# A change to a kernel

A Trainium2 kernel in raw Bass. Each change is traced through the code before it is run; then its result is given, and at the end why.

## The inputs

The reference program's inputs, by name, type and shape:

~~~text
L0_attn_x: float32 [2, 1024, 128]
L0_attn_wq: float32 [128, 128]
L0_attn_bq: float32 [128]
L0_attn_wk: float32 [128, 128]
L0_attn_bk: float32 [128]
L0_attn_wv: float32 [128, 128]
L0_attn_bv: float32 [128]
L0_attn_wo: float32 [128, 128]
L0_attn_bo: float32 [128]
L0_ffn_w1_w: float32 [512, 128]
L0_ffn_w1_s: float32 [512]
L0_ffn_w2_w: float32 [512, 128]
L0_ffn_w2_s: float32 [512]
L0_ffn_h1_w: float32 [512, 512]
L0_ffn_h1_s: float32 [512]
L0_ffn_h2_w: float32 [512, 512]
L0_ffn_h2_s: float32 [512]
L0_ffn_w3_w: float32 [128, 512]
L0_ffn_w3_s: float32 [128]
~~~

## The kernel

This version passes the check below. Lines that stand in the diff are not repeated here, as marked.

~~~python
from contextlib import ExitStack
import concourse.bass as bass
from concourse import mybir
ALU = mybir.AluOpType
ACT = mybir.ActivationFunctionType
AX = mybir.AxisListType
F32 = mybir.dt.float32
BF16 = mybir.dt.bfloat16
P = 128
B, L, D = 2, 1024, 128
H, DH = 16, 8
HID = 512
TOK = B * L
SCALE = 1.0 / H ** 0.5
EPS = 1e-5
C = 512
NC_ = TOK // C
HG = 4
NG = H // HG
G_ALL = B * NG
QC = L // C
U_ALL = G_ALL * QC
KT = L // P
PARTS = 3
ROWS = DH * PARTS * PARTS
# ... lines 26 to 44 stand in the diff
    with ExitStack() as ctx:
        def sb(name, shape, dt=F32):
            return ctx.enter_context(nc.sbuf_tensor(name, shape, dt))
        def sem(name):
            return ctx.enter_context(nc.semaphore(name))
        xT_sb = sb("xT_sb", [P, TOK])
        xres = sb("xres", [P, TOK // P, D])
        wq_sb, wk_sb, wv_sb = (sb(f"w{n}_sb", [P, D]) for n in "qkv")
        wo_sb = sb("wo_sb", [P, NG, D])
        w1_sb, w2_sb = sb("w1_sb", [P, HID]), sb("w2_sb", [P, HID])
        h1_sb, h2_sb = sb("h1_sb", [P, MT, HID]), sb("h2_sb", [P, MT, HID])
        w3_sb = sb("w3_sb", [P, MT, D])
        bq_sb, bk_sb = sb("bq_sb", [P, 1]), sb("bk_sb", [P, 1])
        bv_bc, bo_bc, s3_bc = (sb(n, [P, D]) for n in ("bv_bc", "bo_bc", "s3_bc"))
        s_sb = {n: sb(f"{n}_sb", [P, MT]) for n in ("w1s", "w2s", "h1s", "h2s")}
        ident, ident_bf = sb("ident", [P, P]), sb("ident_bf", [P, P], BF16)
        qk = sb("qk", [P, 4 * HG * L], BF16)
        qx = qk[:, 0:2 * HG * L].rearrange("p (s c h t) -> p s c h t", s=2, c=QC, h=HG)
        kx = qk[:, 2 * HG * L:4 * HG * L].rearrange("p (s h t) -> p s h t", s=2, h=HG)
        attn = sb("attn", [P, U_ALL, C])
        hid = [qk[:, :].bitcast(F32).rearrange("p (m t) -> p m t", m=MT),
               attn[:, :, :].rearrange("p u c -> p (u c)").rearrange("p (m t) -> p m t", m=MT)]
        proj = sb("proj", [P, len(JOBS), C])
        prt = sb("prt", [P, 2 * PARTS * TOK], BF16)
        part = {n: prt[:, a * PARTS * TOK:(a + 1) * PARTS * TOK].rearrange("p (i t) -> p i t", i=PARTS)
                for a, n in enumerate("qk")}
        later = prt[:, :].bitcast(F32)
        den = [proj[:, :, :], later[:, 0:8 * C].rearrange("p (u c) -> p u c", c=C)]
        x1T = later[:, 8 * C:12 * C]
        den_c = [sb(f"den_c{n}", [P, 16 * k]) for n, k in enumerate((8, 6, 1, 1))]
        v_sb = sb("v_sb", [P, G_ALL, KT, HG * DH])
        v_pad = sb("v_pad", [P, 2, KT, HG, 32])
        probs = sb("probs", [P, 2, HG, C])
        negmax = sb("negmax", [P, 2, TURNS])
        zeros = sb("zeros", [P, TURNS])
        mrest = sb("mrest", [P, TURNS])
        mpart = sb("mpart", [P, 2, P // TURNS, TURNS], BF16)
        mT = sb("mT", [P, 2, P], BF16)
        x1 = sb("x1", [P, TOK // P, D])
        gate = sb("gate", [P, 2, C])
        z = sb("z", [P, 2, TILES, D])
        stats, mv = sb("stats", [P, TILES, 6]), sb("mv", [P, 2, TILES, 2])
        veps, rstd, power = sb("veps", [P, TILES]), sb("rstd", [P, 2, TILES]), sb("power", [P, TILES])
# ... lines 88 to 94 stand in the diff
        ident_ready = sem("ident_ready")
        job_done = sem("job_done")
        v_proj = sem("v_proj")
        proj_ready = sem("proj_ready")
        split_act = sem("split_act")
# ... lines 100 to 107 stand in the diff
        msplit_step = sem("msplit_step")
        max_split = sem("max_split")
        max_turned = sem("max_turned")
        max_copied = sem("max_copied")
        mrow_in = [sem(f"mrow_in{s}") for s in range(2)]
        scores = sem("scores")
        exp_done = sem("exp_done")
        pv_done = sem("pv_done")
        unit_out = sem("unit_out")
        den_set = [sem(f"den_set{b}") for b in range(B)]
        DEN = [(0, 0, 8), (1, 0, 6), (1, 6, 7), (1, 7, 8)]
        den_in = [sem(f"den_in{n}") for n in range(len(DEN))]
        den_ready = sem("den_ready")
        den_out = sem("den_out")
        den_back = [sem(f"den_back{n}") for n in range(len(DEN))]
        xres_ready = sem("xres_ready")
        w3_ready = sem("w3_ready")
        chunk_normed = sem("chunk_normed")
        wo_done = sem("wo_done")
        z_ready = sem("z_ready")
        stats_ready = sem("stats_ready")
        var_ready = sem("var_ready")
        pow_step = sem("pow_step")
        rstd_ready = sem("rstd_ready")
        x1_ready = sem("x1_ready")
        x1_turned = sem("x1_turned")
        x1T_ready = sem("x1T_ready")
        gate_mm = sem("gate_mm")
        act_tile = sem("act_tile")
        h0_ready = sem("h0_ready")
        gelu_mm = sem("gelu_mm")
        w3_done = sem("w3_done")
        out_ready = sem("out_ready")
        out_in = sem("out_in")
        block = ctx.enter_context(nc.Block())
# ... lines 143 to 191 stand in the diff
            store_k(1)
# ... lines 193 to 199 stand in the diff
                if not last:
                    sp.wait_ge(scores, i * (STEPS * HG) + STEPS * HG // 2)
                    load_rows(i * 2 + 2, 0)
                load_max(i, 3)
                if not last:
                    load_max(i, 4)
                    sp.wait_ge(scores, i * (STEPS * HG) + STEPS * HG)
# ... lines 207 to 212 stand in the diff
                                (in_ffn, w3_sb[:], w3T.rearrange("(k p) o -> p k o", p=P)),
                                (in_ffn, s3_bc[:], w3s.partition_broadcast(P)),
                                (in_ffn, s_sb["w1s"][:], w1s), (in_ffn, s_sb["w2s"][:], w2s),
                                (in_ffn, s_sb["h1s"][:], h1s), (in_ffn, s_sb["h2s"][:], h2s)):
                sp.dma_start(dst, src).then_inc(n, 16)
            units(ITERS - 1, True)
            def gather(n):
                b, u0, u1 = DEN[n]
                sp.wait_ge(unit_out, b * 8 + u1)
                for j in range(HG):
                    row = attn[32 * j + DH:32 * j + DH + 1, b * 8 + u0:b * 8 + u1, :]
                    sp.dma_start(den_c[n][32 * j:32 * j + 32, :],
                                 row.rearrange("o u c -> o (u c)").rearrange("o (x y) -> o x y", x=32))\
                      .then_inc(den_in[n], 16)
            def spread(n):
                b, u0, u1 = DEN[n]
                sp.wait_ge(den_ready, n + 1)
                dram = den_dram[:, (b * 8 + u0) * C:(b * 8 + u1) * C]
                sp.dma_start(dram.rearrange("j (x y) -> j x y", x=32), den_c[n][:, :]).then_inc(den_out, 16)
                sp.wait_ge(den_out, 16 * n + 16)
                sp.wait_ge(den_set[b], 1)
                for j in range(HG):
                    sp.dma_start(den[b][32 * j:32 * j + DH, u0:u1, :].rearrange("p u c -> p (u c)"),
                                 dram[j].partition_broadcast(DH)).then_inc(den_back[n], 16)
            gather(0)
            spread(0)
            gather(1)
            spread(1)
            gather(2)
# ... lines 242 to 278 stand in the diff
                        exps(i, k + 1, (0, 1))
                    if k % KT == KT - 1:
                        act.wait_ge(pv_done, i * STEPS + k + 1)
                        nc.scalar.activation(attn_flat[:, bass.ds(i * (PER * C) + k // KT * C, C)],
# ... lines 283 to 310 stand in the diff
        @block.gpsimd
        def _(pool):
            nc.gpsimd.memset(kx[64:MROWS, :, :, :], 1.0).then_inc(ones_set, 1)
            pool.wait_ge(ones_set, 1)
            nc.gpsimd.memset(wo_sb[:], 0.0).then_inc(ones_set, 1)
            nc.gpsimd.memset(ident[:], 1.0).then_inc(ident_ready, 1)
            pool.wait_ge(ident_ready, 1)
            nc.gpsimd.affine_select(out=ident[:], in_=ident[:], compare_op=ALU.is_equal, fill=0.0, base=0,
                                    pattern=[[-1, P]], channel_multiplier=1).then_inc(ident_ready, 1)
            pool.wait_ge(ident_ready, 2)
            nc.gpsimd.tensor_copy(ident_bf[:], ident[:]).then_inc(ident_ready, 1)
            nc.gpsimd.memset(power[:], -0.5).then_inc(ones_set, 1)
            nc.gpsimd.memset(v_pad[:], 1.0).then_inc(ones_set, 1)
            nc.gpsimd.memset(mpart[:], 0.0).then_inc(ones_set, 1)
            nc.gpsimd.memset(zeros[:], 0.0).then_inc(ones_set, 1)
            pool.wait_ge(ones_set, 6)
            def stage_v(g, slot):
                nc.gpsimd.tensor_copy(
                    v_pad[:, slot, :, :, 0:DH],
                    v_sb[:, :, :, :].rearrange("p g k (h d) -> p (g k) h d", h=HG)[:, bass.ds(g * KT, KT), :, :]
                ).then_inc(v_staged, 1)
            def split(n):
# ... lines 333 to 339 stand in the diff
                nc.gpsimd.tensor_copy(part[name][:, 1, at], proj[:, n, :]).then_inc(split_pool, 1)
                pool.wait_ge(split_pool, done + 2)
                nc.gpsimd.tensor_tensor(part[name][:, 2, at], proj[:, n, :], part[name][:, 1, at],
                                        ALU.subtract).then_inc(split_pool, 1)
            def split_max(i, w):
                m, parts = negmax[:, w % 2, :], mpart[:, w % 2, :, :]
                done = i * (3 * PER) + 3 * w
                pool.wait_ge(max_taken, i * (PER * TURNS) + w * TURNS + TURNS)
                nc.gpsimd.tensor_tensor(parts[:, 0, :], m, zeros[:], ALU.add).then_inc(msplit_step, 1)
                pool.wait_ge(msplit_step, done + 1)
                nc.gpsimd.tensor_tensor(mrest[:], m, parts[:, 0, :], ALU.subtract).then_inc(msplit_step, 1)
                pool.wait_ge(msplit_step, done + 2)
                nc.gpsimd.tensor_tensor(parts[:, 1, :], mrest[:], zeros[:], ALU.add)\
                  .then_inc(msplit_step, 1)
                pool.wait_ge(msplit_step, done + 3)
                nc.gpsimd.tensor_tensor(parts[:, 2, :], mrest[:], parts[:, 1, :], ALU.subtract)\
                  .then_inc(max_split, 1)
            split(4)
            split(5)
            pool.wait_ge(v_ready, 2)
            stage_v(0, 0)
            stage_v(1, 1)
            split_max(0, 0)
            split(6)
            split(7)
            pool.wait_ge(v_ready, NC_)
            def units(i, last):
                split_max(i, 1)
                split_max(i, 2)
                if not last:
                    pool.wait_ge(pv_done, i * STEPS + STEPS // 2)
                    stage_v(i * 2 + 2, 0)
                split_max(i, 3)
                if not last:
                    split_max(i, 4)
                    pool.wait_ge(pv_done, i * STEPS + STEPS)
# ... lines 376 to 385 stand in the diff
            nc.gpsimd.tensor_tensor(xres[:], xres[:], bo_bc[:, :].unsqueeze(1).broadcast_to([P, TOK // P, D]),
                                    ALU.add).then_inc(xres_ready, 1)
            pool.wait_ge(in_ffn, 160)
# ... lines 389 to 413 stand in the diff
                split(n)
            dve.wait_ge(in_v, 32)
            for c in range(NC_):
                dve.wait_ge(v_proj, c + 1)
                b, k0 = c // (NC_ // B), (c % (NC_ // B)) * TILES
                nc.vector.tensor_tensor(
                    v_sb[:, b * NG:(b + 1) * NG, k0:k0 + TILES, :],
                    ps[:, MAX_BANK + c, :].rearrange("p (t g e) -> p g t e", t=TILES, g=NG),
                    bv_bc[:, :].rearrange("p (g e) -> p g e", g=NG).unsqueeze(2)
                    .broadcast_to([P, NG, TILES, HG * DH]),
                    ALU.add).then_inc(v_ready, 1)
            def turn(i, t):
                dve.wait_ge(max_scores, i * (PER * TURNS) + t + 1)
                if t % TURNS == 0 and t >= 2 * TURNS:
                    dve.wait_ge(max_split, i * PER + t // TURNS - 1)
                bank = MAX_BANK + 2 * (t % 2)
# ... lines 430 to 448 stand in the diff
            def invert(n):
                dve.wait_ge(den_in[n], 64)
                nc.vector.reciprocal(den_c[n][:], den_c[n][:]).then_inc(den_ready, 1)
            def norm(c):
                b, qc = c // QC, c % QC
                if c == 0:
                    dve.wait_ge(den_back[0], 64)
                if c == QC:
                    dve.wait_ge(den_back[1], 64)
                for g in range(NG):
                    u = g * QC + qc
                    if b == B - 1 and g == NG - 1:
                        dve.wait_ge(den_back[2 + qc], 64)
                    ins = nc.vector.tensor_tensor(attn[:, b * 8 + u, :], attn[:, b * 8 + u, :],
# ... lines 463 to 481 stand in the diff
            def gated(c):
                for m in range(MT):
# ... lines 484 to 490 stand in the diff
                dve.wait_ge(wo_done, c + 1)
# ... lines 492 to 498 stand in the diff
            invert(1)
            invert(2)
            invert(3)
            first(0)
            dve.wait_ge(in_ffn, 160)
            for c in range(1, NC_):
                if c + 1 < NC_:
                    norm(c + 1)
# ... lines 507 to 525 stand in the diff
                                 xT_sb[:, c * C:(c + 1) * C], start=True, stop=True).then_inc(job_done, 1)
                if n == 3:
                    pe.wait_ge(in_v, 32)
                    for c in range(NC_):
                        pe.wait_ge(in_x[c], 16)
                        for t in range(TILES):
                            ins = nc.tensor.matmul(ps[:, MAX_BANK + c, t * P:(t + 1) * P],
                                                   xT_sb[:, c * C + t * P:c * C + (t + 1) * P], wv_sb[:],
                                                   start=True, stop=True)
                        ins.then_inc(v_proj, 1)
            def turn(i, t, half):
                slot, qc, h, q = t // (QC * TURNS) % 2, t // TURNS % QC, t % TURNS // QT, t % QT
# ... lines 538 to 545 stand in the diff
                if half == 1:
# ... lines 547 to 563 stand in the diff
                w, kt = k // KT, k % KT
                if kt == 0 and w % QC == 0:
                    pe.wait_ge(v_staged, i * (PER // QC) + w // QC + 1)
                pe.wait_ge(exp_done, i * (STEPS * HG) + k * HG + HG)
                for h in range(HG):
                    ins = nc.tensor.matmul(ps[32 * h:32 * h + 32, PV_BANK, :], v_pad[:, w // QC, kt, h, :],
                                           probs[:, k % 2, h, :], start=(kt == 0), stop=(kt == KT - 1),
                                           tile_position=(0, 32 * h))
                ins.then_inc(pv_done, 1)
            pe.wait_ge(v_ready, NC_)
            for t in range(TURNS + LEAD):
                turn(0, t, 0)
                turn(0, t, 1)
            pe.wait_ge(proj_ready, len(JOBS))
            pe.wait_ge(ident_ready, 3)
            turn_max(0, 0)
            for h in range(HG):
                score(0, 0, h)
            def units(i, last):
# ... lines 583 to 602 stand in the diff
                        turn_max(i, k // KT + 1)
            with pe.Fori(0, ITERS - 1) as i:
                units(i, False)
            units(ITERS - 1, True)
            def out_proj(c):
                b, qc = c // QC, c % QC
                pe.wait_ge(chunk_normed, c + 1)
# ... lines 610 to 672 stand in the diff
def kernel(L0_attn_x, L0_attn_wq, L0_attn_bq, L0_attn_wk, L0_attn_bk, L0_attn_wv, L0_attn_bv,
           L0_attn_wo, L0_attn_bo, L0_ffn_w1_w, L0_ffn_w1_s, L0_ffn_w2_w, L0_ffn_w2_s,
           L0_ffn_h1_w, L0_ffn_h1_s, L0_ffn_h2_w, L0_ffn_h2_s, L0_ffn_w3_w, L0_ffn_w3_s):
    import numpy as np
    import concourse.bacc as bacc
    from concourse.bass_utils import run_bass_kernel_spmd
    def columns(v, n):
        return np.ascontiguousarray(np.asarray(v).reshape(n, -1).T)
    def turned(w):
        return np.ascontiguousarray(np.asarray(w).T)
    x = np.ascontiguousarray(np.asarray(L0_attn_x).reshape(TOK, D))
    arrays = {
        "xT": turned(x), "x": x,
        "wqT": turned(L0_attn_wq), "wkT": turned(L0_attn_wk), "wvT": turned(L0_attn_wv),
        "woT": turned(L0_attn_wo),
        "bq": columns(L0_attn_bq, 1), "bk": columns(L0_attn_bk, 1),
        "bv": np.ascontiguousarray(L0_attn_bv), "bo": np.ascontiguousarray(L0_attn_bo),
        "w1T": turned(L0_ffn_w1_w), "w2T": turned(L0_ffn_w2_w),
        "h1T": turned(L0_ffn_h1_w), "h2T": turned(L0_ffn_h2_w), "w3T": turned(L0_ffn_w3_w),
        "w1s": columns(L0_ffn_w1_s, MT), "w2s": columns(L0_ffn_w2_s, MT),
        "h1s": columns(L0_ffn_h1_s, MT), "h2s": columns(L0_ffn_h2_s, MT),
        "w3s": np.ascontiguousarray(L0_ffn_w3_s),
    }
    nc = bacc.Bacc("TRN2", target_bir_lowering=False, num_devices=1)
    args = {n: nc.dram_tensor(f"in_{n}", a.shape, F32, kind="ExternalInput").ap() for n, a in arrays.items()}
    k_dram = nc.dram_tensor("parts_k", (PARTS, DH, G_ALL, HG, L), BF16, kind="Internal").ap()
    q_dram = nc.dram_tensor("parts_q", (PARTS, DH, QC, G_ALL, HG, C), BF16, kind="Internal").ap()
    den_dram = nc.dram_tensor("den", (HG, U_ALL * C), F32, kind="Internal").ap()
    out = nc.dram_tensor("out", (TOK, D), F32, kind="ExternalOutput").ap()
    build(nc, k_dram=k_dram, q_dram=q_dram, den_dram=den_dram, out=out, **args)
    r = run_bass_kernel_spmd(nc, [{f"in_{n}": a for n, a in arrays.items()}], core_ids=[0])
    return r.results[0]["out"].reshape(B, L, D)
~~~

## The check

Each version is built for the chip and then run in the instruction-level simulator with its race detector on. The run must end, and the outputs must be finite and agree with the reference within bounds. A version can fail by a data race, a semaphore race, a deadlock, NaN or inf, wrong values, a read of memory that it has not written, or a refusal by the build. The simulator fills memory that was never written with NaN and refuses most reads of bytes that still belong to an earlier tile.

## Change 1, to the kernel above

~~~diff
--- before.py
+++ after.py
@@ -26,19 +26,21 @@
 MROWS = ROWS + PARTS
 QT = C // P
 TURNS = HG * QT
-LEAD = 6
+LEAD = 7
 TSTEP = 5
 PER = 4
 STEPS = PER * KT
 ITERS = U_ALL // PER
-LOAD_INC = 16 * 2 * PARTS
-PARTS_INC = 16 * PARTS * (1 + QC)
+LOAD_INC = [16 * 2 * PARTS, 16 * PARTS]
+STORE_INC = 16 * PARTS
 MROW_INC = 16
 MT = HID // P
 TILES = C // P
-ST_BANK, MAX_BANK, PV_BANK, T_BANK = 0, 2, 6, 7
+ST_BANK = [0, 1, 7, 1]
+MAX_BANK, PV_BANK, T_BANK = 2, 6, 7
 JOB_BANKS = [0, 1, 6, 7]
-WO_BANK, X1T_BANK, W3_BANK = 6, 7, 4
+GATE_BANK, WO_BANK, X1T_BANK, GELU_BANK, W3_BANK = 0, 4, 6, 4, 0
+PIECES = [(0, 0, 4), (1, 0, 4), (2, 0, 4), (3, 0, 3), (3, 3, 4)]
 JOBS = [("k", 0), ("k", 1), ("q", 0), ("q", 1), ("k", 2), ("k", 3), ("q", 2), ("q", 3)]
 def build(nc, xT, x, wqT, wkT, wvT, woT, bq, bk, bv, bo, w1T, w2T, h1T, h2T, w3T,
           w1s, w2s, h1s, h2s, w3s, k_dram, q_dram, den_dram, out):
@@ -88,7 +90,7 @@
         ps = ctx.enter_context(nc.psum_tensor("ps", [P, 8, C], F32))
         ps_t = ps[:, T_BANK, :].bitcast(BF16)[:, 0:P]
         in_x = [sem(f"in_x{c}") for c in range(NC_)]
-        in_k, in_q, in_v = sem("in_k"), sem("in_q"), sem("in_v")
+        in_k, in_q, in_v, in_b = sem("in_k"), sem("in_q"), sem("in_v"), sem("in_b")
         in_mid = sem("in_mid")
         in_ffn = sem("in_ffn")
         ones_set = sem("ones_set")
@@ -100,8 +102,9 @@
         split_dve = sem("split_dve")
         split_pool = sem("split_pool")
         v_ready = sem("v_ready")
-        parts_out = [sem(f"parts_out{b}") for b in range(B)]
-        rows_in = [sem(f"rows_in{s}") for s in range(2)]
+        k_out = [sem(f"k_out{b}") for b in range(B)]
+        q_out = [sem(f"q_out{c}") for c in range(NC_)]
+        rows_in = [[sem(f"rows_in{s}{c}") for c in range(QC)] for s in range(2)]
         v_staged = sem("v_staged")
         max_scores = sem("max_scores")
         max_taken = sem("max_taken")
@@ -143,49 +146,57 @@
         @block.sync
         def _(sp):
             xT_c = xT.rearrange("p (c t) -> c p t", c=NC_)
-            sp.dma_start(wk_sb[:], wkT).then_inc(in_k, 16)
-            sp.dma_start(bk_sb[:], bk).then_inc(in_k, 16)
             sp.dma_start(xT_sb[:, 0:C], xT_c[0]).then_inc(in_x[0], 16)
-            sp.dma_start(wq_sb[:], wqT).then_inc(in_q, 16)
-            sp.dma_start(bq_sb[:], bq).then_inc(in_q, 16)
+            sp.dma_start(xT_sb[:, C:2 * C], xT_c[1]).then_inc(in_x[1], 16)
+            sp.dma_start(bk_sb[:], bk).then_inc(in_b, 16)
+            sp.dma_start(bq_sb[:], bq).then_inc(in_b, 16)
+            sp.dma_start(wv_sb[:], wvT).then_inc(in_v, 16)
             for c in range(2, NC_):
                 sp.dma_start(xT_sb[:, c * C:(c + 1) * C], xT_c[c]).then_inc(in_x[c], 16)
-            sp.dma_start(wv_sb[:], wvT).then_inc(in_v, 16)
             sp.dma_start(bv_bc[:], bv.partition_broadcast(P)).then_inc(in_v, 16)
             def store_k(b):
                 for i in range(PARTS):
                     sp.dma_start(k_dram[i, :, b * NG:(b + 1) * NG].rearrange("d g h t -> (g h) d t"),
-                                 part["k"][:, i, b * L:(b + 1) * L]).then_inc(parts_out[b], 16)
+                                 part["k"][:, i, b * L:(b + 1) * L]).then_inc(k_out[b], 16)
             def store_q(c):
                 b, qc = c // QC, c % QC
                 for i in range(PARTS):
                     sp.dma_start(q_dram[i, :, qc, b * NG:(b + 1) * NG].rearrange("d g h t -> (g h) d t"),
-                                 part["q"][:, i, c * C:(c + 1) * C]).then_inc(parts_out[b], 16)
-            def load_rows(g, slot):
+                                 part["q"][:, i, c * C:(c + 1) * C]).then_inc(q_out[c], 16)
+            def load_k(g, slot):
                 for j in range(PARTS):
                     r = slice(DH * PARTS * j, DH * PARTS * (j + 1))
                     src = k_dram[j, :, bass.ds(g, 1)].rearrange("d o h t -> o d (h t)")
                     sp.dma_start(kx[r, slot].rearrange("r h t -> r (h t)"),
-                                 src.broadcast_to([PARTS, DH, HG * L]))\
-                      .then_inc(rows_in[slot], 16)
+                                 src.broadcast_to([PARTS, DH, HG * L])).then_inc(rows_in[slot][0], 16)
+            def load_q(g, slot, qc):
                 for j in range(PARTS):
                     r = slice(DH * PARTS * j, DH * PARTS * (j + 1))
-                    src = q_dram[:, :, :, bass.ds(g, 1)].rearrange("i d c o h t -> (i d) c (o h t)")
-                    sp.dma_start(qx[r, slot].rearrange("r c h t -> r c (h t)"), src)\
-                      .then_inc(rows_in[slot], 16)
+                    sp.dma_start(qx[r, slot, qc].rearrange("r h t -> r (h t)"),
+                                 q_dram[:, :, qc, bass.ds(g, 1)].rearrange("i d o h t -> (i d) (o h t)"))\
+                      .then_inc(rows_in[slot][qc], 16)
+            def load_rows(g, slot):
+                load_k(g, slot)
+                load_q(g, slot, 0)
+                load_q(g, slot, 1)
             def load_max(i, w):
                 slot, qc = w // QC % 2, w % QC
                 sp.wait_ge(max_copied, i * PER + w + 1)
                 sp.dma_start(qx[ROWS:MROWS, slot, qc, :, :].rearrange("i h t -> i (h t)"),
                              mT[0:PARTS * TURNS, w % 2, :]).then_inc(mrow_in[w % 2], 16)
             sp.wait_ge(ones_set, 1)
-            sp.wait_ge(split_dve, 2 * 4)
+            sp.wait_ge(split_dve, 2 * 3)
             store_k(0)
-            for c in range(QC):
-                sp.wait_ge(split_dve, (3 + c) * 4)
-                store_q(c)
-            sp.wait_ge(parts_out[0], PARTS_INC)
-            load_rows(0, 0)
+            sp.wait_ge(split_dve, 3 * 3)
+            store_q(0)
+            sp.wait_ge(k_out[0], STORE_INC)
+            load_k(0, 0)
+            sp.wait_ge(split_dve, 4 * 3)
+            sp.wait_ge(q_out[0], STORE_INC)
+            load_q(0, 0, 0)
+            store_q(1)
+            sp.wait_ge(q_out[1], STORE_INC)
+            load_q(0, 0, 1)
             load_rows(1, 1)
             load_max(0, 0)
             sp.wait_ge(split_pool, 2 * 3)
@@ -193,7 +204,9 @@
             for c in range(QC):
                 sp.wait_ge(split_pool, (3 + c) * 3)
                 store_q(QC + c)
-            sp.wait_ge(parts_out[1], PARTS_INC)
+            sp.wait_ge(k_out[1], STORE_INC)
+            for c in (2, 3):
+                sp.wait_ge(q_out[c], STORE_INC)
             def units(i, last):
                 load_max(i, 1)
                 load_max(i, 2)
@@ -207,6 +220,12 @@
                     load_rows(i * 2 + 3, 1)
             with sp.Fori(0, ITERS - 1) as i:
                 units(i, False)
+            sp.dma_start(xres[:], x.rearrange("(t p) d -> p t d", p=P)).then_inc(in_mid, 16)
+            sp.dma_start(bo_bc[:], bo.partition_broadcast(P)).then_inc(in_mid, 16)
+            sp.wait_ge(ones_set, 2)
+            for j in range(HG):
+                sp.dma_start(wo_sb[32 * j:32 * j + DH, :, :],
+                             woT.rearrange("(g j d) e -> j d g e", g=NG, j=HG)[j]).then_inc(in_mid, 16)
             for n, dst, src in ((in_ffn, w1_sb[:], w1T), (in_ffn, w2_sb[:], w2T),
                                 (in_ffn, h1_sb[:], h1T.rearrange("(k p) o -> p k o", p=P)),
                                 (in_ffn, h2_sb[:], h2T.rearrange("(k p) o -> p k o", p=P)),
@@ -242,37 +261,33 @@
             gather(3)
             spread(2)
             spread(3)
-            out_c = out.rearrange("(c t p) d -> c p t d", p=P, t=TILES)
-            for c in range(NC_):
-                sp.wait_ge(out_ready, c + 1)
-                sp.dma_start(out_c[c], xres[:, c * TILES:(c + 1) * TILES, :]).then_inc(out_in, 16)
-            sp.wait_ge(out_in, 16 * NC_)
+            out_t = out.rearrange("(t p) d -> p t d", p=P)
+            for n, (c, t0, t1) in enumerate(PIECES):
+                sp.wait_ge(out_ready, n + 1)
+                at = slice(c * TILES + t0, c * TILES + t1)
+                sp.dma_start(out_t[:, at, :], xres[:, at, :]).then_inc(out_in, 16)
+            sp.wait_ge(out_in, 16 * len(PIECES))
         @block.scalar
         def _(act):
-            xT_c = xT.rearrange("p (c t) -> c p t", c=NC_)
-            act.dma_start(xT_sb[:, C:2 * C], xT_c[1]).then_inc(in_x[1], 16)
-            act.dma_start(xres[:], x.rearrange("(t p) d -> p t d", p=P)).then_inc(in_mid, 16)
-            act.dma_start(bo_bc[:], bo.partition_broadcast(P)).then_inc(in_mid, 16)
-            act.wait_ge(ones_set, 2)
-            for j in range(HG):
-                act.dma_start(wo_sb[32 * j:32 * j + DH, :, :],
-                              woT.rearrange("(g j d) e -> j d g e", g=NG, j=HG)[j]).then_inc(in_mid, 16)
-            act.wait_ge(in_k, 32)
-            act.wait_ge(in_q, 32)
+            act.dma_start(wk_sb[:], wkT).then_inc(in_k, 16)
+            act.dma_start(wq_sb[:], wqT).then_inc(in_q, 16)
+            act.wait_ge(in_b, 32)
             for n, (name, c) in enumerate(JOBS):
                 act.wait_ge(job_done, n + 1)
                 nc.scalar.activation(proj[:, n, :], ps[:, JOB_BANKS[n % 4], :], ACT.Identity,
                                      bias=(bq_sb if name == "q" else bk_sb)[:, 0:1]).then_inc(proj_ready, 1)
                 act.wait_ge(proj_ready, n + 1)
-                if n >= 4:
-                    nc.scalar.activation(part[name][:, 0, c * C:(c + 1) * C], proj[:, n, :],
-                                         ACT.Copy).then_inc(split_act, 1)
+                nc.scalar.activation(part[name][:, 0, c * C:(c + 1) * C], proj[:, n, :],
+                                     ACT.Copy).then_inc(split_act, 1)
             def exps(i, k, heads=range(HG)):
                 for h in heads:
                     act.wait_ge(scores, i * (STEPS * HG) + k * HG + h + 1)
-                    nc.scalar.activation(probs[:, k % 2, h, :], ps[:, ST_BANK + h % 2, :], ACT.Exp,
+                    nc.scalar.activation(probs[:, k % 2, h, :], ps[:, ST_BANK[h], :], ACT.Exp,
                                          scale=SCALE).then_inc(exp_done, 1)
             attn_flat = attn[:, :, :].rearrange("p u c -> p (u c)")
+            def copy_max(i, w):
+                act.wait_ge(max_turned, i * PER + w + 1)
+                nc.scalar.activation(mT[:, w % 2, :], ps_t, ACT.Copy).then_inc(max_copied, 1)
             def units(i, last):
                 for k in range(STEPS):
                     if not (last and k == STEPS - 1):
@@ -283,28 +298,34 @@
                                              ps[:, PV_BANK, :], ACT.Copy).then_inc(unit_out, 1)
                     if not (last and k == STEPS - 1):
                         exps(i, k + 1, (2, 3))
+                    if k % KT == TSTEP and not (last and k // KT == PER - 1):
+                        copy_max(i, k // KT + 1)
+            copy_max(0, 0)
             exps(0, 0)
             with act.Fori(0, ITERS - 1) as i:
                 units(i, False)
             units(ITERS - 1, True)
             act.wait_ge(in_ffn, 160)
-            for c in range(NC_):
+            def copy_x1(c):
                 act.wait_ge(x1_turned, c + 1)
-                nc.scalar.activation(x1T[:, c * C:(c + 1) * C], ps[:, X1T_BANK, :], ACT.Copy)\
+                nc.scalar.activation(x1T[:, c * C:(c + 1) * C], ps[:, X1T_BANK + c % 2, :], ACT.Copy)\
                   .then_inc(x1T_ready, 1)
-                for m in range(MT):
-                    n = c * MT + m
-                    act.wait_ge(gate_mm, n + 1)
-                    if n >= 2:
-                        act.wait_ge(h0_ready, n - 1)
-                    nc.scalar.activation(gate[:, n % 2, :], ps[:, 2 * (n % 2), :], ACT.Silu,
-                                         scale=s_sb["w1s"][:, m:m + 1]).then_inc(act_tile, 1)
+            copy_x1(0)
+            for n in range(NC_ * MT):
+                c, m = n // MT, n % MT
+                act.wait_ge(gate_mm, n + 1)
+                if n >= 2:
+                    act.wait_ge(h0_ready, n - 1)
+                nc.scalar.activation(gate[:, n % 2, :], ps[:, GATE_BANK + 2 * (n % 2), :], ACT.Silu,
+                                     scale=s_sb["w1s"][:, m:m + 1]).then_inc(act_tile, 1)
+                if m == 1 and c + 1 < NC_:
+                    copy_x1(c + 1)
             for layer, scale in enumerate(("h1s", "h2s")):
                 dst = hid[1 - layer]
                 def chunk(c):
                     for m in range(MT):
                         act.wait_ge(gelu_mm, c * MT + layer * (NC_ * MT) + m + 1)
-                        nc.scalar.activation(dst[:, m, bass.ds(c * C, C)], ps[:, m, :], ACT.Gelu,
+                        nc.scalar.activation(dst[:, m, bass.ds(c * C, C)], ps[:, GELU_BANK + m, :], ACT.Gelu,
                                              scale=s_sb[scale][:, m:m + 1]).then_inc(act_tile, 1)
                 with act.Fori(0, NC_) as c:
                     chunk(c)
@@ -333,7 +354,7 @@
                 name, c = JOBS[n]
                 at = slice(c * C, (c + 1) * C)
                 done = 3 * (n - 4)
-                pool.wait_ge(split_act, n - 3)
+                pool.wait_ge(split_act, n + 1)
                 nc.gpsimd.tensor_tensor(proj[:, n, :], proj[:, n, :], part[name][:, 0, at],
                                         ALU.subtract).then_inc(split_pool, 1)
                 pool.wait_ge(split_pool, done + 1)
@@ -376,10 +397,10 @@
                     stage_v(i * 2 + 3, 1)
             with pool.Fori(0, ITERS - 1) as i:
                 units(i, False)
-            pool.wait_ge(split_dve, 4 * 4)
+            pool.wait_ge(split_dve, 4 * 3)
             pool.wait_ge(split_pool, 3 * 4)
-            for b in range(B):
-                pool.wait_ge(parts_out[b], PARTS_INC)
+            for stored in (*k_out, *q_out):
+                pool.wait_ge(stored, STORE_INC)
             for b in range(B):
                 nc.gpsimd.memset(den[b], 1.0).then_inc(den_set[b], 1)
             pool.wait_ge(in_mid, 96)
@@ -389,25 +410,26 @@
             nc.gpsimd.tensor_tensor(w3_sb[:], w3_sb[:], s3_bc[:, :].unsqueeze(1).broadcast_to([P, MT, D]),
                                     ALU.mult).then_inc(w3_ready, 1)
             units(ITERS - 1, True)
-            for n in range(2 * NC_):
+            for n in range(NC_ + len(PIECES)):
                 pool.wait_ge(var_ready, n + 1)
-                nc.gpsimd.tensor_scalar(veps[:], mv[:, n % 2, :, 1], EPS, None, ALU.add).then_inc(pow_step, 1)
+                k = TILES if n < NC_ else PIECES[n - NC_][2] - PIECES[n - NC_][1]
+                nc.gpsimd.tensor_scalar(veps[:, 0:k], mv[:, n % 2, 0:k, 1], EPS, None, ALU.add)\
+                  .then_inc(pow_step, 1)
                 pool.wait_ge(pow_step, n + 1)
-                nc.gpsimd.tensor_tensor(rstd[:, n % 2, :], veps[:], power[:], ALU.pow).then_inc(rstd_ready, 1)
+                nc.gpsimd.tensor_tensor(rstd[:, n % 2, 0:k], veps[:, 0:k], power[:, 0:k], ALU.pow)\
+                  .then_inc(rstd_ready, 1)
         @block.vector
         def _(dve):
             def split(n):
                 name, c = JOBS[n]
                 at = slice(c * C, (c + 1) * C)
-                done = 4 * n
-                dve.wait_ge(proj_ready, n + 1)
-                nc.vector.tensor_copy(part[name][:, 0, at], proj[:, n, :]).then_inc(split_dve, 1)
-                dve.wait_ge(split_dve, done + 1)
+                done = 3 * n
+                dve.wait_ge(split_act, n + 1)
                 nc.vector.tensor_tensor(proj[:, n, :], proj[:, n, :], part[name][:, 0, at],
                                         ALU.subtract).then_inc(split_dve, 1)
+                dve.wait_ge(split_dve, done + 1)
+                nc.vector.tensor_copy(part[name][:, 1, at], proj[:, n, :]).then_inc(split_dve, 1)
                 dve.wait_ge(split_dve, done + 2)
-                nc.vector.tensor_copy(part[name][:, 1, at], proj[:, n, :]).then_inc(split_dve, 1)
-                dve.wait_ge(split_dve, done + 3)
                 nc.vector.tensor_tensor(part[name][:, 2, at], proj[:, n, :], part[name][:, 1, at],
                                         ALU.subtract).then_inc(split_dve, 1)
             for n in range(4):
@@ -430,19 +452,13 @@
                 nc.vector.tensor_reduce(negmax[:, t // TURNS % 2, t % TURNS:t % TURNS + 1],
                                         ps[:, bank:bank + 2, :], AX.XY, ALU.max, negate=True)\
                   .then_inc(max_taken, 1)
-            def copy_max(i, w):
-                dve.wait_ge(max_turned, i * PER + w + 1)
-                nc.vector.tensor_copy(mT[:, w % 2, :], ps_t).then_inc(max_copied, 1)
             for t in range(TURNS + LEAD):
                 turn(0, t)
-            copy_max(0, 0)
             def units(i, last):
                 for k in range(STEPS):
                     for t in (TURNS + LEAD + 2 * k, TURNS + LEAD + 2 * k + 1):
                         if not (last and t >= PER * TURNS):
                             turn(i, t)
-                    if k % KT == TSTEP and not (last and k // KT == PER - 1):
-                        copy_max(i, k // KT + 1)
             with dve.Fori(0, ITERS - 1) as i:
                 units(i, False)
             units(ITERS - 1, True)
@@ -463,19 +479,20 @@
                                                   den[b][:, u, :], ALU.mult)
                 ins.then_inc(chunk_normed, 1)
             def layernorm(n, psum, add, dst):
-                zc, st, m = z[:, n % 2], stats, mv[:, n % 2]
-                nc.vector.tensor_tensor(zc, psum.rearrange("p (t d) -> p t d", t=TILES), add, ALU.add)\
+                tiles = dst.shape[1]
+                zc, m = z[:, n % 2, 0:tiles], mv[:, n % 2]
+                nc.vector.tensor_tensor(zc, psum.rearrange("p (t d) -> p t d", t=tiles), add, ALU.add)\
                   .then_inc(z_ready, 1)
                 dve.wait_ge(z_ready, n + 1)
-                for t in range(TILES):
-                    ins = nc.vector.bn_stats(st[:, t, :], zc[:, t, :])
+                for t in range(tiles):
+                    ins = nc.vector.bn_stats(stats[:, t, :], zc[:, t, :])
                 ins.then_inc(stats_ready, 1)
                 dve.wait_ge(stats_ready, n + 1)
-                for t in range(TILES):
-                    ins = nc.vector.bn_aggr(m[:, t, :], st[:, t, :])
+                for t in range(tiles):
+                    ins = nc.vector.bn_aggr(m[:, t, :], stats[:, t, :])
                 ins.then_inc(var_ready, 1)
                 dve.wait_ge(rstd_ready, n + 1)
-                for t in range(TILES):
+                for t in range(tiles):
                     ins = nc.vector.tensor_scalar(dst[:, t, :], zc[:, t, :], m[:, t, 0:1],
                                                   rstd[:, n % 2, t:t + 1], ALU.subtract, ALU.mult)
                 return ins
@@ -484,7 +501,7 @@
                     n = c * MT + m
                     dve.wait_ge(act_tile, n + 1)
                     nc.vector.scalar_tensor_tensor(out=hid[0][:, m, c * C:(c + 1) * C],
-                                                   in0=ps[:, 2 * (n % 2) + 1, :], scalar=s_sb["w2s"][:, m:m + 1],
+                                                   in0=ps[:, GATE_BANK + 2 * (n % 2) + 1, :], scalar=s_sb["w2s"][:, m:m + 1],
                                                    in1=gate[:, n % 2, :], op0=ALU.mult, op1=ALU.mult)\
                       .then_inc(h0_ready, 1)
             def first(c):
@@ -492,7 +509,7 @@
                 if c == 0:
                     dve.wait_ge(xres_ready, 1)
                 at = slice(c * TILES, (c + 1) * TILES)
-                layernorm(c, ps[:, WO_BANK, :], xres[:, at, :], x1[:, at, :]).then_inc(x1_ready, 1)
+                layernorm(c, ps[:, WO_BANK + c % 2, :], xres[:, at, :], x1[:, at, :]).then_inc(x1_ready, 1)
             invert(0)
             norm(0)
             norm(1)
@@ -507,19 +524,19 @@
                 first(c)
                 gated(c - 1)
             gated(NC_ - 1)
-            for c in range(NC_):
-                dve.wait_ge(w3_done, c + 1)
-                at = slice(c * TILES, (c + 1) * TILES)
-                layernorm(NC_ + c, ps[:, W3_BANK + c % 2, :], x1[:, at, :], xres[:, at, :])\
+            for n, (c, t0, t1) in enumerate(PIECES):
+                dve.wait_ge(w3_done, n + 1)
+                at = slice(c * TILES + t0, c * TILES + t1)
+                layernorm(NC_ + n, ps[:, W3_BANK + n % 4, 0:(t1 - t0) * P], x1[:, at, :], xres[:, at, :])\
                   .then_inc(out_ready, 1)
         @block.tensor
         def _(pe):
             for n, (name, c) in enumerate(JOBS):
                 pe.wait_ge(in_x[c], 16)
                 if n == 0:
-                    pe.wait_ge(in_k, 32)
+                    pe.wait_ge(in_k, 16)
                 if n == 2:
-                    pe.wait_ge(in_q, 32)
+                    pe.wait_ge(in_q, 16)
                 if n >= 4:
                     pe.wait_ge(proj_ready, n - 3)
                 nc.tensor.matmul(ps[:, JOB_BANKS[n % 4], :], (wq_sb if name == "q" else wk_sb)[:],
@@ -538,8 +555,9 @@
                 if half == 0:
                     if t >= 2:
                         pe.wait_ge(max_taken, i * (PER * TURNS) + t - 1)
-                    if t % (QC * TURNS) == 0:
-                        pe.wait_ge(rows_in[slot], i * LOAD_INC + (t // (PER * TURNS) + 1) * LOAD_INC)
+                    if t % TURNS == 0:
+                        inc = LOAD_INC[qc]
+                        pe.wait_ge(rows_in[slot][qc], i * inc + (t // (PER * TURNS) + 1) * inc)
                 ins = nc.tensor.matmul(ps[:, MAX_BANK + 2 * (t % 2) + half, :],
                                        qx[0:ROWS, slot, qc, h, q * P:(q + 1) * P],
                                        kx[0:ROWS, slot, h, half * C:(half + 1) * C], start=True, stop=True)
@@ -547,17 +565,20 @@
                     ins.then_inc(max_scores, 1)
             def turn_max(i, w):
                 pe.wait_ge(max_split, i * PER + w + 1)
-                pe.wait_ge(max_copied, i * PER + w)
+                if w > 0:
+                    pe.wait_ge(exp_done, i * (STEPS * HG) + ((w - 1) * KT + TSTEP + 1) * HG + 3)
                 nc.tensor.transpose(ps_t, mpart[:, w % 2, :, :].rearrange("p i t -> p (i t)"), ident_bf[:])\
                   .then_inc(max_turned, 1)
             def score(i, k, h):
                 w, kt = k // KT, k % KT
                 slot, qc = w // QC % 2, w % QC
-                if k > 0 or h >= 2:
-                    pe.wait_ge(exp_done, i * (STEPS * HG) + k * HG + h - 1)
+                if k > 0 or h == 3:
+                    pe.wait_ge(exp_done, i * (STEPS * HG) + k * HG + (1 - HG, 0, 3 - HG, 2)[h])
+                if h == 2 and (kt == TSTEP + 2 - KT or (kt == TSTEP + 2 and k > 0)):
+                    pe.wait_ge(max_copied, i * PER + (k - TSTEP - 2) // KT + 2)
                 if kt == 0 and h == 0:
                     pe.wait_ge(mrow_in[w % 2], i * (PER // 2 * MROW_INC) + (w // 2 + 1) * MROW_INC)
-                nc.tensor.matmul(ps[:, ST_BANK + h % 2, :], kx[0:MROWS, slot, h, kt * P:(kt + 1) * P],
+                nc.tensor.matmul(ps[:, ST_BANK[h], :], kx[0:MROWS, slot, h, kt * P:(kt + 1) * P],
                                  qx[0:MROWS, slot, qc, h, :], start=True, stop=True)\
                   .then_inc(scores, 1)
             def product(i, k):
@@ -583,20 +604,18 @@
                 for k in range(STEPS):
                     more = not (last and k == STEPS - 1)
                     t = TURNS + LEAD + 2 * k
-                    turns = not (last and t >= PER * TURNS)
-                    if more:
-                        score(i, k + 1, 0)
-                        score(i, k + 1, 1)
+                    end = PER * TURNS if last else 2 * PER * TURNS
+                    for h in (0, 1, 2):
+                        if more:
+                            score(i, k + 1, h)
                     product(i, k)
-                    if turns:
+                    if t < end:
                         turn(i, t, 0)
                     if more:
-                        score(i, k + 1, 2)
-                    if turns:
+                        score(i, k + 1, 3)
+                    if t < end:
                         turn(i, t, 1)
-                    if more:
-                        score(i, k + 1, 3)
-                    if turns:
+                    if t + 1 < end:
                         turn(i, t + 1, 0)
                         turn(i, t + 1, 1)
                     if k % KT == TSTEP and not (last and k // KT == PER - 1):
@@ -610,63 +629,63 @@
                 if c == 0:
                     pe.wait_ge(in_mid, 96)
                     pe.wait_ge(unit_out, U_ALL)
-                if c >= 1:
-                    pe.wait_ge(z_ready, c)
+                if c >= 2:
+                    pe.wait_ge(z_ready, c - 1)
                 for t in range(TILES):
                     for g in range(NG):
-                        ins = nc.tensor.matmul(ps[:, WO_BANK, t * P:(t + 1) * P],
+                        ins = nc.tensor.matmul(ps[:, WO_BANK + c % 2, t * P:(t + 1) * P],
                                                attn[:, b * 8 + g * QC + qc, t * P:(t + 1) * P], wo_sb[:, g, :],
                                                start=(g == 0), stop=(g == NG - 1))
                 ins.then_inc(wo_done, 1)
             def turn_x1(c):
                 pe.wait_ge(x1_ready, c + 1)
-                if c >= 1:
-                    pe.wait_ge(x1T_ready, c)
+                if c >= 2:
+                    pe.wait_ge(x1T_ready, c - 1)
                 for t in range(TILES):
-                    ins = nc.tensor.transpose(ps[:, X1T_BANK, t * P:(t + 1) * P], x1[:, c * TILES + t, :],
-                                              ident[:])
+                    ins = nc.tensor.transpose(ps[:, X1T_BANK + c % 2, t * P:(t + 1) * P],
+                                              x1[:, c * TILES + t, :], ident[:])
                 ins.then_inc(x1_turned, 1)
-            def gate_products(c):
-                if c == 0:
-                    pe.wait_ge(in_ffn, 160)
+            def gate_products(c, ms):
                 pe.wait_ge(x1T_ready, c + 1)
-                for m in range(MT):
+                for m in ms:
                     n = c * MT + m
                     if n >= 2:
                         pe.wait_ge(h0_ready, n - 1)
                     for a, w in enumerate((w1_sb, w2_sb)):
-                        ins = nc.tensor.matmul(ps[:, 2 * (n % 2) + a, :], w[:, m * P:(m + 1) * P],
+                        ins = nc.tensor.matmul(ps[:, GATE_BANK + 2 * (n % 2) + a, :], w[:, m * P:(m + 1) * P],
                                                x1T[:, c * C:(c + 1) * C], start=True, stop=True)
                     ins.then_inc(gate_mm, 1)
             out_proj(0)
             out_proj(1)
             turn_x1(0)
-            gate_products(0)
-            for c in range(1, NC_):
+            pe.wait_ge(in_ffn, 160)
+            for c in range(NC_):
+                if c + 2 < NC_:
+                    out_proj(c + 2)
+                gate_products(c, (0, 1))
                 if c + 1 < NC_:
-                    out_proj(c + 1)
-                turn_x1(c)
-                gate_products(c)
+                    turn_x1(c + 1)
+                gate_products(c, (2, 3))
             for layer, w in enumerate((h1_sb, h2_sb)):
                 src = hid[layer]
-                if layer == 0:
-                    pe.wait_ge(h0_ready, NC_ * MT)
                 with pe.Fori(0, NC_) as c:
+                    if layer == 0:
+                        pe.wait_ge(h0_ready, c * MT + MT)
                     for m in range(MT):
                         pe.wait_ge(act_tile, c * MT + (layer + 1) * (NC_ * MT) + m - MT + 1)
                         for k in range(MT):
-                            ins = nc.tensor.matmul(ps[:, m, :], w[:, k, m * P:(m + 1) * P],
+                            ins = nc.tensor.matmul(ps[:, GELU_BANK + m, :], w[:, k, m * P:(m + 1) * P],
                                                    src[:, k, bass.ds(c * C, C)],
                                                    start=(k == 0), stop=(k == MT - 1))
                         ins.then_inc(gelu_mm, 1)
             pe.wait_ge(w3_ready, 1)
-            for c in range(NC_):
+            for n, (c, t0, t1) in enumerate(PIECES):
                 pe.wait_ge(act_tile, (2 * NC_ + c + 1) * MT)
-                if c >= 2:
-                    pe.wait_ge(z_ready, NC_ + c - 1)
-                for t in range(TILES):
+                if n >= 4:
+                    pe.wait_ge(z_ready, NC_ + n - 3)
+                for t in range(t0, t1):
                     for k in range(MT):
-                        ins = nc.tensor.matmul(ps[:, W3_BANK + c % 2, t * P:(t + 1) * P],
+                        ins = nc.tensor.matmul(ps[:, W3_BANK + n % 4, (t - t0) * P:(t - t0 + 1) * P],
                                                hid[0][:, k, c * C + t * P:c * C + (t + 1) * P], w3_sb[:, k, :],
                                                start=(k == 0), stop=(k == MT - 1))
                 ins.then_inc(w3_done, 1)
~~~

### Trace

1. Hunks in order.
 - Constants: `LEAD` 6 to 7; `LOAD_INC` becomes [96, 48]; `STORE_INC` 48; `ST_BANK = [0, 1, 7, 1]`; new GATE/WO/X1T/GELU/W3 banks; `PIECES`.
 - Semaphores: `in_b`, `k_out`, `q_out`, `rows_in[slot][qc]`.
 - Sync: load order, split stores and loads of k and q, then `xres`, `bo_bc`, `wo_sb` after the Fori; piecewise output.
 - Scalar: loads of wk and wq, part 0 of every split, `copy_max`, FFN copies reordered.
 - GpSimd: wait counts and piece widths.
 - Vector: three split steps per job, `copy_max` removed, layernorm by width, banks.
 - Tensor: waits per qc, `turn_max`, `score`, unit order, tail banks and pieces.

2. Constants needed for the counts: KT = 1024/128 = 8; TURNS = 4*4 = 16; G_ALL = 8; U_ALL = 16; PER = 4; STEPS = 32; ITERS = 4. The Fori covers i = 0, 1, 2, and `units(ITERS - 1, True)` is i = 3.

3. Input loads. `wk_sb` and `wq_sb` give in_k = 16 and in_q = 16, and the Tensor queue waits 16 on each. The biases give in_b = 32, and Scalar waits 32 before the first bias read. `wv_sb` and `bv_bc` give in_v = 32, waited in full. in_x[1] is incremented once, now by Sync. These match.

4. Splits. Scalar writes part 0 for every n after `act.wait_ge(proj_ready, n + 1)`. Does Vector subtract before that copy has read `proj`? `dve.wait_ge(split_act, n + 1)` stands before the subtract. The three Vector steps give 3 per job: waits done+1 and done+2 cover the read-after-writes. GpSimd also waits n + 1 for n = 4 to 7, as split_act now counts every job.

5. Stores and first loads. `store_k(0)` waits split_dve 6 (jobs 0, 1); `store_q(0)` waits 9 (job 2); `store_q(1)` follows wait 12. Each store is three DMAs, 48, equal to STORE_INC, waited before the matching load. GpSimd waits 12 on split_dve and 48 on all six store semaphores before it overwrites `proj` and `prt` through `den`.

6. Row waits. `load_k` gives 48 and `load_q(…, 0)` another 48 on rows_in[slot][0]: 96. `load_q(…, 1)` gives 48 on rows_in[slot][1]. Tensor at t = 0 waits 96, at t = 16 waits 48, at t = 32 uses slot 1 and waits 96, at t = 64 with i = 0 waits 192 on slot 0. The reload of slot 0 is issued at scores 64, that is 16 steps in, and t = 64 belongs to k = 20. No cycle arises there.

7. LEAD 7. The prologue does t = 0 to 22; units do 23+2k and 24+2k. In the last call, k = 20 has t = 63, with t+1 = 64 skipped on Tensor by `t + 1 < end` and on Vector by `t >= PER * TURNS`. The turn counts agree. Turns of w = 4 (t = 64 to 79) end at k = 28, before the transpose at k = 29.

8. Score banks. Can a score overwrite a bank whose exp is unread? The offsets (1-HG, 0, 3-HG, 2) give: h = 0 waits 4k-3, so exp (k-1, 0); h = 1 waits 4k, so exp (k-1, 3), the last reader of bank 1; h = 2 waits 4k-1, exp (k-1, 2); h = 3 waits 4k+2, exp (k, 1). Each earlier reader of the bank is covered.

9. Bank 7 is shared by h = 2 and `ps_t`. `turn_max(i, w)` for w > 0 waits exp_done ((w-1)*8+6)*4+3. For w = 1 that is 27, the h = 2 exp of step 6, the last score put into bank 7 before it. At w = 0 the job readers are closed by `pe.wait_ge(proj_ready, len(JOBS))`. So the transpose does not meet an exp's read.

10. Does the next h = 2 score spare the unread transpose? After the transpose at k = 5, the next h = 2 score is step 7. Its condition is `kt == TSTEP + 2 - KT or (kt == TSTEP + 2 and k > 0)`, that is kt == -1 (never) or kt == 7. It waits `max_copied` for i*4 + (k-7)//8 + 2. At i = 0, k = 7: 2. Copies by then: `copy_max(0, 0)` and w = 1, giving 2. The very first score(0, 0, 2) is behind the mrow_in wait at h = 0, whose DMA waited for max_copied 1.

11. Middle trips: i = 1, k = 15: 4+1+2 = 7. Copies are 1+4 after i = 0, plus w = 1 and w = 2, so 7. For i = 0, k = 31: 0+3+2 = 5; copies 1+4 = 5, the fourth made at k = 29 with w = 4. Correct while the Fori runs.

12. Last call, i = 3. Tensor issues score(3, k+1, h) while `more`, which is false only at k = 31. At k = 30 it issues score(3, 31, 2): kt = 31 % 8 = 7 and k > 0, so the wait is 3*4 + (31-7)//8 + 2 = 17. The `score` function has no `last` argument to exempt it.

13. How many increments can max_copied get? Its only producer is now Scalar's `copy_max`. Prologue: 1. For i = 0, 1, 2: k = 5, 13, 21, 29, four each, 12. For i = 3: `not (last and k // KT == PER - 1)` drops k = 29, leaving 3. The total is 16. Tensor likewise issues no `turn_max` at k = 29 in the last call, so a seventeenth copy has no source.

14. Could anything later supply it? Tensor's stream is in order, so product(3, 30) stands behind this wait. Scalar needs scores for (3, 31, 2), which never come, and no later Scalar code increments `max_copied`. Sync's gathers wait on unit_out, and Vector's inverses wait on den_in; all stop. 16 is final.

15. Could a race come first? `copy_max` writes mT[w%2]; the load of w-2 was awaited through mrow_in by the score of w-2, which precedes turn_max(w) on Tensor. Scalar reads bank 7 for both exp and copy on one engine. The Sync loads of `xres`, `bo_bc` and `wo_sb` come to 6*16 = 96, matching in_mid, and are issued before the last units, so GpSimd is not stuck.

16. The tail (pieces, banks 4 to 7 for WO and X1T, GELU banks 4 to 7) lies after the block. z_ready for pieces waits NC_+n-3, at n = 4 five, which frees bank 0 from piece 0; nothing there acts sooner.

17. Weighing: the prologue and three Fori trips balance, and the last call demands 17 of a semaphore that ends at 16. This holds on every schedule. The forecast is a hang at step 31 of the last trip, with Tensor stopped at its h = 2 score.

Verdict before the run: it deadlocks (chance of passing: 3 in 100).

### Result

The version deadlocked.

~~~text
DeadlockException: Deadlock detected!
simulate(): machine quiescent with 56 timeline(s) still parked — deadlock:
  core 0 I-1179: parked on SemWait { wait: SyncWait { sync_type: semaphore, id: 138, ant_name: Some("scores"), wait_mode: sem_ge_imm, wait_value: Some(511), wait_reg: None }, receive_overhead_ns: 8 }
  core 0 I-1534: parked on SemWait { wait: SyncWait { sync_type: semaphore, id: 160, ant_name: Some("var_ready"), wait_mode: sem_ge_imm, wait_value: Some(1), wait_reg: None }, receive_overhead_ns: 35 }
[cut]
~~~

## Trying a fix

Steps 12 and 13 found it. Scalar's exp of (3, 31, 2) is parked on scores 511 = 384 + 124 + 3; GpSimd waits for var_ready 1. Tensor's wait for max_copied 17 is not in the cut message. The last call must skip that wait.

~~~diff
--- before.py
+++ after.py
@@ -570,10 +570,10 @@
                 nc.tensor.transpose(ps_t, mpart[:, w % 2, :, :].rearrange("p i t -> p (i t)"), ident_bf[:])\
                   .then_inc(max_turned, 1)
-            def score(i, k, h):
+            def score(i, k, h, last=False):
                 w, kt = k // KT, k % KT
                 slot, qc = w // QC % 2, w % QC
                 if k > 0 or h == 3:
                     pe.wait_ge(exp_done, i * (STEPS * HG) + k * HG + (1 - HG, 0, 3 - HG, 2)[h])
-                if h == 2 and (kt == TSTEP + 2 - KT or (kt == TSTEP + 2 and k > 0)):
+                if h == 2 and kt == TSTEP + 2 and not (last and w == PER - 1):
                     pe.wait_ge(max_copied, i * PER + (k - TSTEP - 2) // KT + 2)
                 if kt == 0 and h == 0:
@@ -608,5 +608,5 @@
                     for h in (0, 1, 2):
                         if more:
-                            score(i, k + 1, h)
+                            score(i, k + 1, h, last)
                     product(i, k)
                     if t < end:
~~~

Only score(3, 31, 2) loses its wait. No transpose enters bank 7 after w = 3 there, and step 23 already waited for copy 16; the exp_done wait still guards the bank. The dropped kt == -1 arm never held. The Fori keeps its waits. The tail, reached for the first time, could hide a second fault, but its bank and piece counts, recounted from the printed lines, close. Chance of passing: 85 in 100.

The patched version passed the check.

The run confirms that skipping the `max_copied` wait in the last call ends the hang and uncovers no second fault in the tail; the patched version was not run on a chip. It cures the fault. The `score` call for h = 3 may omit `last`, since the wait is for h = 2. Every wait that a real copy answers stays, so no overlap or part of the change is given up.

## Why change 1 failed

The deciding rule is in the code: a wait above a semaphore's final total never ends. Before the change, scores used banks 0 and 1, away from `ps_t`, and on Tensor only `turn_max` waited for `max_copied`, under the same `last` guard as the copies; Sync's `load_max` also waits for it, for at most 16 in the last call. A chip would hang as well (not run); the Trainium skill's page on debugging hangs names unsatisfiable semaphore waits as a usual cause.

The trace in hindsight. The forecast was right. Steps 12 and 13 decided it, and both recount correctly.

Step 14 is false in "Sync's gathers wait on unit_out, and Vector's inverses wait on den_in; all stop". `unit_out` reaches 15 at k = 23 of the last trip, while gathers 0, 1 and 2 need 8, 14 and 15, so these and inverses 0 to 2 can run. Of the gathers and inverses, only `gather(3)`, needing 16, and `invert(3)` stop for want of `unit_out`. The conclusion that 16 is final for `max_copied` stands.

The failing run did not reach the tail of step 16; the patched version ran through it and passed.

To carry over. When a wait is added inside a helper that a peeled last trip also calls, compute the value demanded there and compare it with the producer's final total, counting every increment that the producer's own `last` guard drops.
